# A change to a kernel

A Trainium2 kernel in raw Bass. Each change is traced through the code before it is run; then its result is given, and at the end why.

## The kernel

This version passes the check below. Parts that the changes do not touch are left out, as marked.

~~~python
import concourse.bass as bass
from concourse import mybir
from concourse.alu_op_type import AluOpType as ALU
from contextlib import ExitStack
def flamingo(nc, x, ctx_kv, g_xattn, g_ffn, Wq, bq, Wk, bk, Wv, bv, Wo, bo, w_router, w1, w2, w3, out):
    f32, f32r, i32, bf16 = mybir.dt.float32, mybir.dt.float32r, mybir.dt.int32, mybir.dt.bfloat16
    ACT, AX = mybir.ActivationFunctionType, mybir.AxisListType
    B, SQ, EMB = x.shape
    SK = ctx_kv.shape[2]
    HEADS, HD = 16, EMB // 16
    KC = 3
    KW = SK // KC
    P = 128
    DC = EMB // P
    PAIRS = HEADS // 2
    SKP = SK + 1
    QW = 2 * SQ
    KQ = SKP + QW
    LN_EPS = 1e-5
    ONE_ROW = 96
    NSLOT = 3
    NX = 16
    GB = 4
    NG = B // GB
    NE, _, F = w1.shape
    TOK = B * SQ
    TOP = 2
    FC = (F + P - 1) // P
    TILES = TOP * TOK // P + NE - 1
    PER_E = TOK // P
    ROWS = (NE * PER_E + NE) * P
    EARLY, SNAP = 28, 4
    TW = 64
    NS = 3
    NXG, NY = 6, 4
    NI, NIS, GATE = 16, 8, 19
    xn_dram = nc.dram_tensor("xn_scratch", (TOK + P, EMB), f32, kind="Internal").ap()
    table = nc.dram_tensor("slot_table", (ROWS, 2), i32, kind="Internal").ap()
    ctx = ExitStack()
    late = ExitStack()
    with ctx, late:
        def sb(name, shape, dt=f32):
            return ctx.enter_context(nc.sbuf_tensor(name, shape, dt))
        def sem(name):
            return ctx.enter_context(nc.semaphore(name))
# ... lines 46 to 61 left out
        KLO, QHI, KHI, QLO = 0, SKP, KQ, KQ + SKP
        v_sb = sb("v_sb", [KW, NSLOT, KC, HEADS, HD + 1])
        negmax = sb("negmax", [SQ, 2, 2, 4])
        negmax_t = sb("negmax_t", [8, 2, SQ], f32r)
        NP = 14
# ... lines 67 to 69 left out
        lg = sb("lg", [SQ, 2, GB, NE])
# ... lines 71 to 74 left out
        both = sb("both", [SQ, GB, NE], bf16)
# ... lines 76 to 82 left out
        before, ones = sb("before", [SQ, SQ], bf16), sb("ones", [SQ, SQ], bf16)
# ... lines 84 to 87 left out
        n_tiles, n_rest, ct_a, ct_b, n_gap = (sb(n, [1, NE]) for n in ("n_tiles", "n_rest", "ct_a", "ct_b", "n_gap"))
# ... lines 89 to 91 left out
        e_idx, s_idx, w_idx = (sb(n, [1, TW], i32) for n in ("e_idx", "s_idx", "w_idx"))
# ... lines 93 to 99 left out
        split = late.enter_context(nc.sbuf_tensor("split", [P, 2, DC, 2 * KQ], f32r))
        stack = late.enter_context(nc.sbuf_tensor("stack", [ONE_ROW + 1, NSLOT, PAIRS, KQ], f32r))
        ctx_l, ctx_h = (late.enter_context(nc.sbuf_tensor(n, [P, NSLOT, DC, SKP], f32r)) for n in ("ctx_l", "ctx_h"))
        ctx_raw = late.enter_context(nc.sbuf_tensor("ctx_raw", [P, DC, SK], f32))
        probs = late.enter_context(nc.sbuf_tensor("probs", [KW, NP, 4 * SQ], f32))
        late.close()
        w3_lo, w3_hi = sb("w3_lo", [P, NE, F]), sb("w3_hi", [P, NE, F])
        w2_sb = sb("w2_sb", [P, FC, NE, EMB])
# ... lines 108 to 112 left out
        ps = ctx.enter_context(nc.psum_tensor("ps", [P, 8, 512], f32))
        WARM = 56
        MAXB, EXPB, PVB, BA, BB_, BC = 0, 2, 4, 5, 6, 7
        XTB, AB, BB, HTB, YB = 0, 1, 2, 3, 4
# ... lines 117 to 119 left out
        s_w2h, s_w2l, s_htl = sem("s_w2h"), sem("s_w2l"), sem("s_htl")
# ... lines 121 to 136 left out
        s_max_ps, s_max, s_nm_ps, s_nm_t = (sem(n) for n in ("s_max_ps", "s_max", "s_nm_ps", "s_nm_t"))
# ... lines 138 to 142 left out
        s_xn2, s_xn2_ps, s_xn2_t, s_lg_ps, s_lg = (sem(n) for n in ("s_xn2", "s_xn2_ps", "s_xn2_t", "s_lg_ps", "s_lg"))
        s_xn2st = [sem(f"s_xn2st{n}") for n in range(GB)]
        s_wr_ps, s_wr_t = sem("s_wr_ps"), sem("s_wr_t")
        s_shift, s_rexp, s_both, s_cum, s_rank = (sem(n) for n in ("s_shift", "s_rexp", "s_both", "s_cum", "s_rank"))
# ... lines 147 to 150 left out
        s_tot, s_map = sem("s_tot"), sem("s_map")
        s_w13, s_w2 = sem("s_w13"), sem("s_w2")
# ... lines 153 to 157 left out
        FIRST, LAST = -3, B
        MAX_IN = (0, 1, 2, 3, 5, 7, 9, 10)
        MAP_AT = [(GB * SNAP + n, k) for n, k in ((8, 2), (8, 5), (9, 1), (9, 2), (9, 5), (11, 2), (11, 5), (12, 2), (12, 5), (13, 1), (13, 2), (13, 5))]
        SPLIT, PARTS = 4, 13
        SPARE = 32 * DC + 16 * (B - GB * (SNAP + 1))
        LG, RK, CT = 384, 400, 440
        UNITS = [list(range(n, n + GB)) for n in range(0, B, GB)]
        NU = len(UNITS)
        def routed_in(i):
            if i == B - 1:
                return NU - 2
            return (i - 6) // GB if i >= 6 and (i - 6) % GB == 0 and (i - 6) // GB < NU - 2 else None
        def settled_in(i):
            return (i - 7) // GB if i >= 7 and (i - 7) % GB == 0 and (i - 7) // GB < NU - 2 else None
        def placed_before(u):
            return TOP * sum(len(UNITS[n]) for n in range(u % 2, u, 2))
        def placed(n, g):
            return 16 * TOP * sum(len(UNITS[u]) for u in range(g, n, 2))
        def wait(eng, s, v):
            if v > 0:
                eng.wait_ge(s, v)
        def place_of(n):
            return (n - B) % NSLOT
        def max_banks(c, t):
            if c == 0 and t % 2:
                return EXPB, EXPB + 1
            return (BB_, BC) if c == B - 1 and t in (3, 5) else (MAXB, MAXB + 1)
        def stacked(n):
            return 256 * (n // NSLOT + 1) - (96 if n % NSLOT == 0 else 0)
        def live(n):
            return n if 0 <= n < B else None
        def raw_of(b):
            return ctx_raw[:, :, :] if b >= NSLOT else staged[1][:, DC * SK * b:DC * SK * b + DC * SK].rearrange("p (c s) -> p c s", c=DC)
        def w2_parts(e):
            n = F - P * (FC - 1)
            return [tuple(w[:, 0:FC - 1, e, :] for w in (w2_sb, w2_h, w2_l)), tuple(w[0:n, FC - 1, e, :] for w in (w2_sb, w2_h, w2_l))]
        def xrow(n):
            return xa[:, n % NX, :]
        def bc_e(ap):
            return ap.rearrange("p (b o) -> p b o", o=1).broadcast_to([SQ, GB, NE])
        def bc_b(ap):
            return ap.rearrange("p (o e) -> p o e", o=1).broadcast_to([SQ, GB, NE])
        block = ctx.enter_context(nc.Block())
        @block.sync
        def _(sp):
            def load_ctx(b):
                if b > NSLOT:
                    sp.wait_ge(s_clo, b)
                sp.dma_start(raw_of(b), ctx_kv[b, :, :].rearrange("(c p) s -> p c s", p=P)).then_inc(s_ctx[b % NSLOT], 16)
            def load_x(g):
                if g >= 4:
                    wait(sp, s_xn2, GB * (g - 3))
                    for n in range(GB):
                        wait(sp, s_x2st[n], 16 * (g - 3))
                sp.dma_start(xa[:, GB * g % NX:GB * g % NX + GB, :], x[GB * g:GB * g + GB, :, :].rearrange("b q d -> q b d")).then_inc(s_x[g % 4], 16)
# ... lines 213 to 215 left out
            sp.dma_start(wk_raw, Wk.rearrange("(k p) n -> p k n", p=P)).then_inc(s_wk, 16)
            sp.dma_start(bq_sb[:, :], bq.rearrange("(k p) -> p k", p=P), allow_slow_non_contiguous=True).then_inc(s_wq, 16)
            sp.dma_start(bk_sb[:, :], bk.rearrange("(k p) -> p k", p=P), allow_slow_non_contiguous=True).then_inc(s_wk, 16)
            sp.dma_start(wv_raw, Wv.rearrange("(k p) n -> p k n", p=P)).then_inc(s_wv, 16)
            load_ctx(1)
            load_ctx(2)
            def store_x2(b):
                wait(sp, s_st2, b + 1)
                sp.dma_start(out[SQ * b:SQ * b + SQ, :], xrow(b)).then_inc(s_x2st[b % GB], 16)
            def store_xn2(r):
                if r == GB * (SNAP + 1):
                    sp.wait_ge(s_spare, SPARE)
                sp.wait_ge(s_xn2 if r < B - 1 else s_xn2_end, min(r + 1, B - 1) if r < B - 1 else 1)
                sp.dma_start(xn_dram[SQ * r:SQ * r + SQ, :], xn2[:, r % GB, :]).then_inc(s_xn2st[r % GB], 16)
            def load_idx(t):
                at = sp.value_load(s_idx[0:1, t:t + 1], min_val=0, max_val=ROWS // P - 1)
                wait(sp, s_idx_in[t % NIS], 16 * (t // NIS))
                sp.dma_start(idx[:, t % NI, :], table.rearrange("(t p) c -> t p c", p=P)[bass.ds(at, 1), :, :].rearrange("t p c -> p (t c)")
                             ).then_inc(s_idx_in[t % NIS], 16)
            for i in range(FIRST, LAST + 1):
                s, a = live(i + 2), live(i + 3)
                if i == LAST - 2:
                    sp.wait_ge(s_map, 1)
                    for g in range(2):
                        sp.wait_ge(s_scat[g], placed(SNAP + 1, g))
                    sp.sem_inc(s_met_sp, 1)
                if a is not None and NSLOT - 1 <= a < B - 1:
# ... lines 243 to 248 left out
                    def from_high(g):
                        rows, pr = slice(32 * g, 32 * g + 32), slice(DC * g, DC * g + DC)
                        sp.dma_start(dst[0:32, pr, 0:SKP], src[rows, :, KHI:KHI + SKP]).then_inc(s_stack[s % NSLOT], 16)
                        sp.dma_start(dst[0:32, pr, SKP:KQ], src[rows, :, QHI:QHI + QW]).then_inc(s_stack[s % NSLOT], 16)
                    def from_low(g):
                        rows, pr = slice(32 * g, 32 * g + 32), slice(DC * g, DC * g + DC)
                        sp.dma_start(dst[32:64, pr, :], src[rows, :, KLO:KLO + KQ]).then_inc(s_stack[s % NSLOT], 16)
                        sp.dma_start(dst[64:96, pr, :], src[rows, :, KHI:KHI + KQ]).then_inc(s_stack[s % NSLOT], 16)
# ... lines 257 to 289 left out
                for n in (2 * i - 6, 2 * i - 5) if 3 <= i < 8 else (i + 2,) if 8 <= i < 14 else ():
                    sp.dma_start(w1_sb[:, n // NE, n % NE, :], w1[n % NE, P * (n // NE):P * (n // NE) + P, :]).then_inc(s_w13, 16)
                if i >= 7 and i % GB == 3 and (i + 9) // GB < NG:
                    load_x((i + 9) // GB)
                if i == LAST - 2:
                    sp.wait_ge(s_stack[(B - 1) % NSLOT], stacked(B - 1))
                    sp.wait_ge(s_w13, 16 * DC * NE)
                    for e in range(NE):
                        sp.dma_start(w3_lo[:, e, :], w3[e, 0:P, :]).then_inc(s_w13, 16)
                    sp.wait_ge(s_exp_ps, 12 * (B - 2) + 6)
                    sp.wait_ge(s_nmrow[0][(B - 1) % NSLOT], 32 * ((B - 1) // NSLOT + 1))
                    for e in range(NE):
                        if e == 3:
                            sp.wait_ge(s_exp_ps, 12 * (B - 1))
                        sp.dma_start(w3_hi[:, e, :], w3[e, P:2 * P, :]).then_inc(s_w13, 16)
                    for t in range(4):
                        load_idx(t)
                if i == LAST - 1:
                    sp.wait_ge(s_nmrow[1][(B - 1) % NSLOT], 32 * ((B - 1) // NSLOT + 1))
                    for c in range(FC):
                        n = min(P, F - P * c)
                        sp.dma_start(w2_sb[0:n, c, :, :], w2[:, P * c:P * c + n, :].rearrange("e p d -> p e d")).then_inc(s_w2, 16)
                    for t in range(4, NI):
                        load_idx(t)
            store_xn2(B - 2)
            store_x2(B - 1)
            store_xn2(B - 1)
            for t in range(TILES):
                sp.wait_ge(s_add[t % NIS], 16 * (t // NIS + 1))
                sp.sem_inc(s_done, 1)
                if t + NI < EARLY:
                    load_idx(t + NI)
                if t == GATE:
                    sp.wait_ge(s_map, 2)
                    for g in range(2):
# ... lines 325 to 331 left out
        def _(gp):
# ... lines 333 to 352 left out
            gp.wait_ge(s_msk, 1)
            def nm_rows(c, half):
                wait(gp, s_nm_t, 2 * c + half + 1)
                wait(gp, s_exp_ps, 12 * (c - NSLOT + 1))
                gp.sem_inc(s_met_gp, 1)
                dst = stack[ONE_ROW:ONE_ROW + 1, place_of(c), 4 * half:4 * half + 4, :].bitcast(f32)
                for h in range(2):
                    gp.dma_start(dst[:, :, SKP + SQ * h:SKP + SQ * h + SQ],
                                 negmax_t[4 * h:4 * h + 4, half, :].bitcast(f32)).then_inc(s_nmrow[half][c % NSLOT], 16)
            def stack_first():
                src, dst = split[:, 0, :, :].bitcast(f32), stack[:, place_of(0), :, :].bitcast(f32)
# ... lines 364 to 374 left out
            def place(u, j, k):
                gp.wait_ge(s_slots, u + 1)
                gp.sem_inc(s_met_gp, 1)
                gp.indirect_dma_start(table, bass.IndirectOffsetOnAxis(ap=slots_i[:, u % 2, GB * k + j:GB * k + j + 1], axis=0),
                                      pay[:, UNITS[u][j], k, :], None).then_inc(s_scat[u % 2], 16)
            def ctx_low(a):
                gp.wait_ge(s_chi, a + 1)
                gp.wait_ge(s_clo, a)
                gp.tensor_tensor(ctx_l[:, a % NSLOT, :, 0:SK], raw_of(a),
                                 ctx_h[:, a % NSLOT, :, 0:SK].bitcast(f32), ALU.subtract).then_inc(s_clo, 1)
            def queries(a):
                gp.wait_ge(s_q_raw, a + 1)
# ... lines 387 to 457 left out
            def stored(n_batches):
                for n in range(GB):
                    gp.wait_ge(s_xn2st[n], 16 * (n_batches // GB))
                    gp.wait_ge(s_x2st[n], 16 * (n_batches // GB))
                gp.sem_inc(s_met_gp, 1)
            def gather(t):
                gp.wait_ge(s_idx_in[t % NIS], 16 * (t // NIS + 1))
                wait(gp, s_xg_ps, t - NXG + 1)
                gp.sem_inc(s_met_gp, 1)
                gp.indirect_dma_start(xg[:, t % NXG, :], None, xn_dram, bass.IndirectOffsetOnAxis(ap=idx[:, t % NI, 0:1], axis=0)
                                      ).then_inc(s_xg[t % NXG], 16)
            def add(t):
                if t > 0:
                    done = gp.value_load(w_idx[0:1, t:t + 1], min_val=1, max_val=TILES)
                    gp.wait_ge(s_done, done)
                gp.wait_ge(s_y, t + 1)
                gp.sem_inc(s_met_gp, 1)
                gp.indirect_dma_start(out, bass.IndirectOffsetOnAxis(ap=idx[:, t % NI, 0:1], axis=0), y[:, t % NY, :], None,
                                      compute_op=ALU.add).then_inc(s_add[t % NIS], 16)
            AHEAD = 4
# ... lines 478 to 492 left out
        def _(act):
            def load_x(g):
                act.dma_start(xa[:, GB * g:GB * g + GB, :], x[GB * g:GB * g + GB, :, :].rearrange("b q d -> q b d")).then_inc(s_x[g], 16)
            def load_out_weights(g):
                for m in range(2):
                    act.dma_start(wo_sb[64 * g + 32 * m:64 * g + 32 * m + 32, :, :],
                                  Wo.rearrange("(m k g r) n -> m g r k n", m=2, k=2, g=2)[m, g, :, :, :]).then_inc(s_wo, 16)
                    act.dma_start(bv_col[64 * g + 32 * m:64 * g + 32 * m + 32, :],
                                  bv.rearrange("(m k g r) -> m g r k", m=2, k=2, g=2)[m, g, :, :], allow_slow_non_contiguous=True).then_inc(s_bv, 16)
            act.dma_start(gates_in[:, 0:1], g_xattn.rearrange("(a b) -> a b", a=1).broadcast_to([SQ, 1])).then_inc(s_gate, 16)
            act.dma_start(gates_in[:, 1:2], g_ffn.rearrange("(a b) -> a b", a=1).broadcast_to([SQ, 1])).then_inc(s_gate, 16)
# ... lines 504 to 506 left out
            def root1(g):
                act.wait_ge(s_half1, g + 1)
                act.activation(lnv1[:, :], half1[:, :], ACT.Ln, scale=-2.0).then_inc(s_ln1, 1)
                act.wait_ge(s_ln1, g + 1)
                act.activation(lnr1[:, :], lnv1[:, :], ACT.Exp, scale=-0.5).then_inc(s_rs1, 1)
            def turned(t):
                act.wait_ge(s_xg_ps, t + 1)
                wait(act, s_b, t - NS + 1)
                act.activation(xg_t[:, t % NS, :, :], ps[:, XTB, 0:DC * P], ACT.Copy).then_inc(s_xg_t, 1)
            def root2(r):
                act.wait_ge(s_half2, r + 1)
                act.activation(lnv2[:, :], half2[:, :], ACT.Ln, scale=-2.0).then_inc(s_ln2, 1)
                act.wait_ge(s_ln2, r + 1)
                act.activation(lnr2[:, :], lnv2[:, :], ACT.Exp, scale=-0.5).then_inc(s_rs2, 1)
            def route_exp(u):
                act.wait_ge(s_shift, u + 1)
                act.activation(r_exp[:, :], r_exp[:, :], ACT.Exp).then_inc(s_rexp, 1)
            def value_out(s, ch, bank):
                act.wait_ge(s_v_ps, KC * s + ch + 1)
                if ch == 0:
                    wait(act, s_pv, 4 * (s - NSLOT + 1))
                act.activation(v_sb[:, s % NSLOT, ch, :, 0:HD], ps[0:KW, bank, 0:EMB].rearrange("p (h d) -> p h d", d=HD), ACT.Copy).then_inc(s_v, 1)
            def ctx_high(a):
                act.wait_ge(s_ctx[a % NSLOT], 16 * (a // NSLOT + 1))
                wait(act, s_v_ps, KC * (a - NSLOT + 1))
                act.activation(ctx_h[:, a % NSLOT, :, 0:SK], raw_of(a), ACT.Copy).then_inc(s_chi, 1)
            act.wait_ge(s_x[0], 16)
            load_out_weights(0)
# ... lines 535 to 539 left out
            def step(i):
# ... lines 541 to 543 left out
                for k in range(12):
# ... lines 545 to 550 left out
                    if k == 10 and r is not None:
                        act.wait_ge(s_xn2_ps, r + 1)
                        wait(act, s_lg_ps, r - GB + 1)
                        act.activation(xn2_t[:, r % GB, :, :], ps[:, BC, 0:DC * SQ], ACT.Copy).then_inc(s_xn2_t, 1)
                    if b is not None:
# ... lines 556 to 572 left out
                    if k == 3 and a is not None:
                        act.wait_ge(s_xn_ps, a + 1)
                        wait(act, s_q_ps, a)
                        act.activation(xn_t[:, :, :], ps[:, BB_, P:P + DC * SQ], ACT.Copy).then_inc(s_xn_t, 1)
                    if k in ((7, 9) if i == FIRST else (4, 9)) and a is not None:
                        m = k // 9
                        act.wait_ge(s_k_ps, DC * a + m + 1)
                        if a >= 2:
                            act.wait_ge(s_stack[(a - 2) % NSLOT], stacked(a - 2))
                        act.activation(split[:, a % 2, m, KHI:KHI + SK], ps[:, BB_ if m else BC, 0:SK], ACT.Identity, bias=bk_sb[:, m:m + 1]).then_inc(s_khi, 1)
                    if k == 6 and a is not None:
                        act.wait_ge(s_q_ps, a + 1)
# ... lines 585 to 607 left out
                    if k == 10 and i == B - 1:
                        turned(0)
            def negmax_out(c, half, bank):
                act.wait_ge(s_nm_ps, 2 * c + half + 1)
                if c > 0:
                    act.wait_ge(s_nmrow[half][(c - 1) % NSLOT], 32 * ((c - 1) // NSLOT + 1))
                act.activation(negmax_t[:, half, :], ps[0:8, bank, 0:SQ], ACT.Copy).then_inc(s_nm_t, 1)
            def third_batch():
                value_out(0, 2, BC)
                act.wait_ge(s_xn_ps, 3)
                act.activation(xn_t[:, :, :], ps[:, BB_, P:P + DC * SQ], ACT.Copy).then_inc(s_xn_t, 1)
                act.wait_ge(s_q_ps, 3)
                act.wait_ge(s_qhi, 2)
# ... lines 621 to 625 left out
                for m in range(DC):
                    act.wait_ge(s_k_ps, 2 * DC + m + 1)
                    act.activation(split[:, 0, m, KHI:KHI + SK], ps[:, BB_ if m else BC, 0:SK], ACT.Identity, bias=bk_sb[:, m:m + 1]).then_inc(s_khi, 1)
            for i in range(FIRST, LAST):
                step(i)
# ... lines 631 to 634 left out
            def attention_out(e):
                act.wait_ge(s_pv, 4 * e + 4)
                act.wait_ge(s_ot_ps, e)
                act.activation(pv_t[:, :, :], ps[:, PVB, 0:4 * SQ], ACT.Copy).then_inc(s_pv_t, 1)
            def out_turned(e):
                act.wait_ge(s_on_ps, e + 1)
                act.wait_ge(s_o_ps, e)
                act.activation(o_t[:, :, :], ps[:, BA, 0:DC * SQ], ACT.Copy).then_inc(s_o_t, 1)
            def norm_turned(r):
                act.wait_ge(s_xn2_ps, r + 1)
                act.wait_ge(s_lg_ps, r - GB + 1)
                act.activation(xn2_t[:, r % GB, :, :], ps[:, BC, 0:DC * SQ], ACT.Copy).then_inc(s_xn2_t, 1)
            root2(B - 2)
            route_exp(NU - 2)
            for t in range(TILES + 1):
# ... lines 650 to 655 left out
                if t > 0:
                    act.wait_ge(s_h_ps, t)
                    wait(act, s_y_ps, t - 1)
                    if t - 1 < PARTS:
                        act.activation(h_t[:, :, :], ps[:, HTB, 0:FC * P], ACT.Copy).then_inc(s_h_t, 1)
                    else:
                        act.activation(ht_h[:, :, :], ps[:, HTB, 0:FC * P].rearrange("p (c q) -> p c q", c=FC), ACT.Copy).then_inc(s_h_t, 1)
                if 0 <= t - SPLIT < NE:
                    if t == SPLIT:
                        act.wait_ge(s_pv, 4 * B)
                        act.wait_ge(s_w2, 16 * FC)
                    for raw, high, low in w2_parts(t - SPLIT):
                        act.activation(high, raw, ACT.Copy).then_inc(s_w2h, 1)
# ... lines 669 to 674 left out
                if t == 1:
                    out_turned(B - 1)
                if t == 2:
                    act.preload_act_table_set("natural_log_exp_and_others")
                    root2(B - 1)
                if t == 4:
                    act.preload_act_table_set("natural_log_exp_and_others")
                    route_exp(NU - 1)
        @block.vector
        def _(dve):
            chain = [0]
            def link(ins):
                chain[0] += 1
                ins.then_inc(s_link, 1)
                dve.wait_ge(s_link, chain[0])
            def ctx_low(a):
                dve.wait_ge(s_chi, a + 1)
                dve.tensor_tensor(ctx_l[:, a, :, 0:SK], raw_of(a), ctx_h[:, a, :, 0:SK].bitcast(f32),
                                  ALU.subtract).then_inc(s_clo, 1)
            def weight_low(raw, low, high, n):
                dve.wait_ge(s_whi, n)
                dve.tensor_tensor(low[:, :, :], raw, high[:, :, :].bitcast(f32), ALU.subtract).then_inc(s_wlo, 1)
            def rows_of(g, rows):
                dve.wait_ge(s_x[g % 4], 16 * (g // 4 + 1))
                for n in rows:
                    last = dve.bn_stats(st1[:, n, :], xrow(GB * g + n))
                link(last)
                for n in rows:
                    last = dve.bn_aggr(mv1[:, g % 2, n, :], st1[:, n, :])
                if GB - 1 in rows:
                    link(last)
                    halve1(g)
            def halve1(g):
                dve.tensor_scalar(half1[:, :], mv1[:, g % 2, :, 1], LN_EPS, -0.5, ALU.add, ALU.mult).then_inc(s_half1, 1)
            def polish1(g):
                dve.wait_ge(s_rs1, g + 1)
                link(dve.tensor_tensor(lnt1[:, :], lnr1[:, :], lnr1[:, :], ALU.mult))
                link(dve.tensor_tensor(lnt1[:, :], lnt1[:, :], half1[:, :], ALU.mult))
                dve.scalar_tensor_tensor(out=rstd1[:, g % 2, :], in0=lnt1[:, :], scalar=1.5, in1=lnr1[:, :], op0=ALU.add,
                                         op1=ALU.mult).then_inc(s_rstd1, 1)
                dve.wait_ge(s_rstd1, g + 1)
            def polish2(r):
                dve.wait_ge(s_rs2, r + 1)
                link(dve.tensor_tensor(lnt2[:, :], lnr2[:, :], lnr2[:, :], ALU.mult))
                link(dve.tensor_tensor(lnt2[:, :], lnt2[:, :], half2[:, :], ALU.mult))
                dve.scalar_tensor_tensor(out=rstd2[:, r % 2:r % 2 + 1], in0=lnt2[:, :], scalar=1.5, in1=lnr2[:, :], op0=ALU.add,
                                         op1=ALU.mult).then_inc(s_rstd2, 1)
# ... lines 722 to 728 left out
                def over_e(ap):
                    return ap.rearrange("p (b o) -> p b o", o=1).broadcast_to([SQ, n, NE])
                def over_b(ap):
                    return ap.rearrange("p (o e) -> p o e", o=1).broadcast_to([SQ, n, NE])
# ... lines 733 to 798 left out
            def step(i):
# ... lines 800 to 803 left out
                for k in range(12):
# ... lines 805 to 825 left out
                        dve.wait_ge(s_rsum, e + 1)
                        wait(dve, s_on_ps, e)
                        dve.tensor_tensor(o_nat[:, :].rearrange("p (h d) -> p h d", d=HD), heads[:, :, 0:HD],
                                          rsum[:, :].rearrange("p (h o) -> p h o", o=1).broadcast_to([SQ, HEADS, HD]), ALU.mult).then_inc(s_o_nat, 1)
                    if k == 10 and e is not None:
                        dve.wait_ge(s_o_ps, e + 1)
                        dve.wait_ge(s_xb, e + 1)
                        dve.scalar_tensor_tensor(out=xrow(e), in0=ps[0:SQ, BA, 0:EMB], scalar=tanh_g[:, 0:1], in1=xrow(e),
                                                 op0=ALU.mult, op1=ALU.add).then_inc(s_x2, 1)
                    if k in (5, 10) and a is not None:
                        m = k // 10
                        dve.wait_ge(s_khi, DC * a + m + 1)
                        dve.scalar_tensor_tensor(out=split[:, a % 2, m, KLO:KLO + SK], in0=ps[:, BB_ if m else BC, 0:SK], scalar=bk_sb[:, m:m + 1],
                                                 in1=split[:, a % 2, m, KHI:KHI + SK].bitcast(f32), op0=ALU.add,
                                                 op1=ALU.subtract).then_inc(s_klo, 1)
                    if k in MAX_IN and c is not None:
                        t = MAX_IN.index(k)
                        half, p4 = t // 4, t % 4
                        dve.wait_ge(s_max_ps, 8 * c + t + 1)
                        if p4 == 0:
                            wait(dve, s_nm_ps, 2 * c + half - 1)
                        m1, m2 = max_banks(c, t)
                        dve.tensor_reduce(negmax[:, half, :, p4], ps[0:SQ, m1:m2 + 1, 0:SK], axis=AX.X, op=ALU.max, negate=True).then_inc(s_max, 1)
                    if k == 10 and e is not None:
                        dve.wait_ge(s_x2, e + 1)
                        dve.bn_stats(st2[:, :], xrow(e)).then_inc(s_st2, 1)
                    if k == 5 and i == -1:
                        dve.wait_ge(s_tanh, 1)
                        dve.wait_ge(s_bo, 16)
                        link(dve.tensor_scalar(bo_gated[:, :], bo_sb, tanh_g[:, 0:1], None, ALU.mult))
                        dve.wait_ge(s_bv, 64)
                        for n in range(DC):
                            last = dve.tensor_scalar(o_t[:, n, :], head_rows[:, 0:1].broadcast_to([P, SQ]), 0.0, bv_col[:, n:n + 1], ALU.mult, ALU.add)
                        last.then_inc(s_bvb, 1)
                    if k == 9 and i == -1:
                        dve.wait_ge(s_bo_ps, 1)
                        dve.scalar_tensor_tensor(out=bo_gated[:, :], in0=ps[0:SQ, BA, 0:EMB], scalar=tanh_g[:, 0:1], in1=bo_gated[:, :],
                                                 op0=ALU.mult, op1=ALU.add).then_inc(s_bog, 1)
                    if k == 1 and r is not None:
                        polish2(r)
                    if k == 5 and i % GB == 0 and 1 <= i // GB + 1 < NG:
                        polish1(i // GB + 1)
                    if i == -2 and k == 8:
                        rows_of(1, (0, 1))
                    if i == -1 and k == 11:
                        rows_of(1, (2, 3))
                    if i >= 0 and i % GB == 1 and (i + 7) // GB < NG and k == 1:
                        rows_of((i + 7) // GB, (0, 1))
                    if i >= 0 and i % GB == 3 and (i + 5) // GB < NG and k in (1, 2):
                        rows_of((i + 5) // GB, (k + 1,))
                    if k == 11 and e is not None:
                        dve.wait_ge(s_st2, e + 1)
                        wait(dve, s_xn2, e - 1)
                        link(dve.bn_aggr(mv2[:, e % 2, :], st2[:, :]))
                        dve.tensor_scalar(half2[:, :], mv2[:, e % 2, 1:2], LN_EPS, -0.5, ALU.add, ALU.mult).then_inc(s_half2, 1)
                    if k == 11 and i == GB * SNAP + 7:
                        dve.wait_ge(s_tot, 1)
                        link(dve.tensor_copy(n_rest[:, :], ps[0:1, BB_, CT:CT + NE]))
                    if (i, k) in MAP_AT:
                        early_map(MAP_AT.index((i, k)))
                    if k == 11 and r is not None:
                        dve.wait_ge(s_lg_ps, r + 1)
                        dve.tensor_copy(lg[:, r // GB % 2, r % GB, :], ps[0:SQ, BB_, LG:LG + NE]).then_inc(s_lg, 1)
                    if routed is not None and k == (2 if i == B - 1 else 1):
                        dve.wait_ge(s_lg, GB * routed + GB)
                        route(routed, 0)
                    if routed is not None and k == (5 if i == B - 1 else 2):
                        route(routed, 1)
                    if routed is not None and k == 5:
                        route(routed, 6)
                    if i == B - 1 and k == 8:
                        route(routed, 2)
                    if routed is not None and k == 11:
                        route(routed, 3)
                    if settled is not None and k == 1:
                        route(settled, 2)
                    if settled is not None and k == 5:
                        route(settled, 4)
# ... lines 904 to 906 left out
                if i == -2:
                    for m in range(DC):
                        dve.wait_ge(s_khi, 2 * DC + m + 1)
                        dve.scalar_tensor_tensor(out=split[:, 0, m, KLO:KLO + SK], in0=ps[:, BB_ if m else BC, 0:SK], scalar=bk_sb[:, m:m + 1],
                                                 in1=split[:, 0, m, KHI:KHI + SK].bitcast(f32), op0=ALU.add, op1=ALU.subtract).then_inc(s_klo, 1)
                if i == 2:
                    dve.wait_ge(s_iota, 1)
# ... lines 914 to 919 left out
            def counted(of, limits):
                counts = of.rearrange("p (e o) -> p e o", o=1).broadcast_to([1, NE, PER_E])
                link(dve.tensor_tensor(n_cmp[:, :, :], counts, limits[:, :].rearrange("p (o n) -> p o n", o=1).broadcast_to([1, NE, PER_E]), ALU.is_gt))
            def partial(src, part):
                old, new = (ct_a, ct_b) if part % 2 else (ct_b, ct_a)
                if part == 0:
                    link(dve.tensor_copy(ct_a[:, :], src[:, :]))
                else:
                    d = 1 << part - 1
                    dve.tensor_copy(new[:, 0:d], old[:, 0:d])
                    link(dve.tensor_tensor(new[:, d:NE], old[:, d:NE], old[:, 0:NE - d], ALU.add))
            def summed(src):
                for part in range(4):
                    partial(src, part)
                return ct_b
            def over_t(ap, n):
                return ap.rearrange("p (o e) -> p o e", o=1).broadcast_to([1, n, NE])
            def compared(ends, n, at):
                link(dve.tensor_tensor(e_cmp[:, 0:n, :], over_t(ends, n), at[:, 0:n].rearrange("p (t o) -> p t o", o=1).broadcast_to([1, n, NE]), ALU.is_le))
            def scaled(out, factors, n):
                link(dve.tensor_tensor(out[:, 0:n, :], e_cmp[:, 0:n, :], over_t(factors, n), ALU.mult))
            def added(out, parts, n):
                link(dve.tensor_reduce(out[:, 0:n], parts[:, 0:n, :], axis=AX.X, op=ALU.add))
            def early_map(part):
                n = EARLY
                if part == 0:
                    counted(n_rest[:, :], floors)
                    link(dve.tensor_reduce(n_tiles[:, :], n_cmp[:, :, :], axis=AX.X, op=ALU.add))
                if part in (1, 2):
                    partial(n_tiles, 2 * part - 2)
                    partial(n_tiles, 2 * part - 1)
                if part == 3:
                    link(dve.tensor_scalar(taken_c[:, :], ct_b[:, :], float(EARLY), None, ALU.min))
                    dve.memset(taken[:, NE:NE + 1], 0.0)
                if part == 4:
                    dve.tensor_copy(taken[:, 0:1], taken_c[:, 0:1])
                    link(dve.tensor_tensor(taken[:, 1:NE], taken_c[:, 1:NE], taken_c[:, 0:NE - 1], ALU.subtract))
                    link(dve.tensor_scalar(n_gap[:, :], taken[:, 0:NE], -1.0, float(PER_E), ALU.mult, ALU.add))
                if part == 5:
                    compared(taken_c[:, :], n, tile_no)
                if part == 6:
                    added(e_tile, e_cmp, n)
                    dve.tensor_copy(e_idx[:, 0:n], e_tile[:, 0:n])
                if part == 7:
                    scaled(e_mul, n_gap[:, :], n)
                if part == 8:
                    added(s_tile, e_mul, n)
                if part == 9:
                    scaled(e_mul, taken[:, 0:NE], n)
                    link(dve.tensor_tensor(s_tile[:, 0:n], s_tile[:, 0:n], tile_no[:, 0:n], ALU.add))
                if part == 10:
                    added(w_tile, e_mul, n)
                    dve.tensor_copy(s_idx[:, 0:n], s_tile[:, 0:n])
                if part == 11:
                    link(dve.tensor_scalar(w_tile[:, 0:n], w_tile[:, 0:n], 1.0, None, ALU.max))
                    dve.tensor_copy(w_idx[:, 0:n], w_tile[:, 0:n]).then_inc(s_map, 1)
            def late_map(part):
                rest = TILES - EARLY
                if part == 0:
                    dve.wait_ge(s_tot, 2)
                    counted(ps[0:1, BC, 0:NE], thresh)
                    link(dve.tensor_reduce(n_tiles[:, :], n_cmp[:, :, :], axis=AX.X, op=ALU.add))
# ... lines 982 to 993 left out
                if part == 2:
# ... lines 995 to 1003 left out
                    dve.tensor_copy(s_idx[:, EARLY:TILES], s_tile[:, 0:rest])
                    dve.tensor_copy(w_idx[:, EARLY:TILES], w_tile[:, 0:rest]).then_inc(s_map, 1)
            def heads_out(e):
                dve.wait_ge(s_ot_ps, e + 1)
                heads = ps[0:SQ, BA, :].rearrange("p (h c) -> p h c", c=32)
                dve.reciprocal(rsum[:, :], heads[:, :, HD]).then_inc(s_rsum, 1)
                dve.wait_ge(s_rsum, e + 1)
                dve.wait_ge(s_on_ps, e)
                dve.tensor_tensor(o_nat[:, :].rearrange("p (h d) -> p h d", d=HD), heads[:, :, 0:HD],
                                  rsum[:, :].rearrange("p (h o) -> p h o", o=1).broadcast_to([SQ, HEADS, HD]), ALU.mult).then_inc(s_o_nat, 1)
            def residual(e):
                dve.wait_ge(s_o_ps, e + 1)
                dve.wait_ge(s_xb, e + 1)
                dve.scalar_tensor_tensor(out=xrow(e), in0=ps[0:SQ, BA, 0:EMB], scalar=tanh_g[:, 0:1], in1=xrow(e),
                                         op0=ALU.mult, op1=ALU.add).then_inc(s_x2, 1)
                dve.wait_ge(s_x2, e + 1)
                dve.bn_stats(st2[:, :], xrow(e)).then_inc(s_st2, 1)
                dve.wait_ge(s_st2, e + 1)
                dve.wait_ge(s_xn2, e - 1)
                link(dve.bn_aggr(mv2[:, e % 2, :], st2[:, :]))
                dve.tensor_scalar(half2[:, :], mv2[:, e % 2, 1:2], LN_EPS, -0.5, ALU.add, ALU.mult).then_inc(s_half2, 1)
            def last_norm(r):
                polish2(r)
                dve.wait_ge(s_rstd2, r + 1)
                dve.wait_ge(s_xn2_ps, r - GB + 1)
                dve.wait_ge(s_xn2st[r % GB], 16 * (r // GB))
                dve.tensor_scalar(xn2[:, r % GB, :], xrow(r), mv2[:, r % 2, 0:1], rstd2[:, r % 2:r % 2 + 1], ALU.subtract, ALU.mult).then_inc(s_xn2_end, 1)
            def take_logits(r):
                dve.wait_ge(s_lg_ps, r + 1)
                dve.tensor_copy(lg[:, r // GB % 2, r % GB, :], ps[0:SQ, BB_, LG:LG + NE]).then_inc(s_lg, 1)
            for i in range(FIRST, LAST):
                step(i)
            polish2(B - 2)
            for t in range(TILES + 1):
                if t == 2:
                    residual(B - 1)
                if t - 1 >= PARTS:
                    dve.wait_ge(s_h_t, t)
                    dve.tensor_tensor(ht_l[:, :, :], ps[:, HTB, 0:FC * P].rearrange("p (c q) -> p c q", c=FC), ht_h[:, :, :].bitcast(f32),
                                      ALU.subtract).then_inc(s_htl, 1)
                if t < TILES:
                    dve.wait_ge(s_silu, t + 1)
# ... lines 1046 to 1055 left out
                if t == 3:
                    take_logits(B - 1)
                    dve.wait_ge(s_lg, B)
                    route(NU - 1, 0)
                if t > 0:
# ... lines 1061 to 1083 left out
        def _(pe):
# ... lines 1085 to 1087 left out
            def exps(b, k):
# ... lines 1089 to 1091 left out
                if k == 0 and b == 0:
                    pe.wait_ge(s_max, 8)
                if k % 6 == 0:
                    pe.wait_ge(s_nmrow[k // 6][b % NSLOT], 32 * (b // NSLOT + 1))
# ... lines 1096 to 1131 left out
            def value_proj(s, ch, bank):
                for j, (c, w) in enumerate(((ctx_h, wv_h), (ctx_l, wv_h), (ctx_h, wv_l))):
                    for n in range(DC):
                        last = pe.matmul(ps[0:KW, bank, 0:EMB], c[:, s % NSLOT, n, KW * ch:KW * ch + KW], w[:, n, :],
                                         start=(j + n == 0), stop=(j + n == DC + 1))
                last.then_inc(s_v_ps, 1)
            def key_proj(a, m, bank):
                for j, (w, c) in enumerate(((wk_h, ctx_h), (wk_l, ctx_h), (wk_h, ctx_l))):
                    for n in range(DC):
                        last = pe.matmul(ps[:, bank, 0:SKP], w[:, n, P * m:P * m + P], c[:, a % NSLOT, n, :],
                                         start=(j + n == 0), stop=(j + n == DC + 1))
                last.then_inc(s_k_ps, 1)
            def negmax_turn(c, half, bank):
                pe.wait_ge(s_max, 8 * c + 4 * half + 4)
                pe.transpose(ps[0:8, bank, 0:SQ], negmax[:, half, :, :].rearrange("p a b -> p (a b)"), ident[0:SQ, 0:SQ]).then_inc(s_nm_ps, 1)
            def turn2(r, bank):
                for m in range(DC):
                    last = pe.transpose(ps[:, bank, SQ * m:SQ * m + SQ], xn2[:, r % GB, P * m:P * m + P], ident[0:SQ, 0:SQ])
                last.then_inc(s_xn2_ps, 1)
            def logits(r, bank, col):
                pe.wait_ge(s_xn2_t, r + 1)
                for m in range(DC):
                    last = pe.matmul(ps[0:SQ, bank, col:col + NE], xn2_t[:, r % GB, m, :], wr_t[:, m, :], start=(m == 0), stop=(m == DC - 1))
                last.then_inc(s_lg_ps, 1)
            def ranks(u, bank):
                n = len(UNITS[u])
# ... lines 1158 to 1171 left out
            def step(i):
# ... lines 1173 to 1176 left out
                for k in range(12):
                    if k == 1 and (a is not None or b is not None):
                        if i >= 3:
                            pe.wait_ge(s_lg, i - 2)
                            if settled_in(i) is not None:
                                pe.wait_ge(s_slot, settled_in(i) + 1)
# ... lines 1183 to 1281 left out
                    if k == 9 and r is not None:
# ... lines 1283 to 1289 left out
                        if i == B - 2:
                            pe.wait_ge(s_max, 8 * (B - 1) + 6)
                        turn2(r, BC)
                    if k == 9 and e is not None:
# ... lines 1294 to 1299 left out
                    if k == 10 and i == B - 1:
                        pe.wait_ge(s_max, 8 * B)
                        turn_rows(0)
                    if k == 11 and s is not None:
# ... lines 1304 to 1308 left out
                    if k == 11 and r is not None:
# ... lines 1310 to 1313 left out
                        else:
                            pe.wait_ge(s_lg, i - 2)
                        if routed is not None:
                            ranks(routed, BB_)
                        logits(r, BB_, LG)
                        if i == GB * SNAP + 7:
                            pe.wait_ge(s_cum, SNAP + 1)
                            pe.matmul(ps[0:1, BB_, CT:CT + NE], ones[:, 0:1], cum[:, SNAP % 2, :], start=True, stop=True).then_inc(s_tot, 1)
            def turn_rows(t):
                pe.wait_ge(s_xg[t % NXG], 16 * (t // NXG + 1))
                wait(pe, s_xg_t, t)
                for k in range(DC):
                    last = pe.transpose(ps[:, XTB, P * k:P * k + P], xg[:, t % NXG, P * k:P * k + P], ident[:, :])
                last.then_inc(s_xg_ps, 1)
# ... lines 1328 to 1350 left out
            def attention_out(e):
                pe.wait_ge(s_x2, e)
                pe.wait_ge(s_pv_t, e + 1)
                for g in range(4):
                    last = pe.transpose(ps[0:SQ, BA, P * g:P * g + P], pv_t[:, g, :], ident[:, :])
                last.then_inc(s_ot_ps, 1)
            def out_turned(e):
                pe.wait_ge(s_o_nat, e + 1)
                for m in range(DC):
                    last = pe.transpose(ps[:, BA, SQ * m:SQ * m + SQ], o_nat[:, P * m:P * m + P], ident[0:SQ, 0:SQ])
                last.then_inc(s_on_ps, 1)
            def out_proj(e):
                pe.wait_ge(s_o_t, e + 1)
                for n in range(DC):
                    last = pe.matmul(ps[0:SQ, BA, 0:EMB], o_t[:, n, :], wo_sb[:, n, :], start=(n == 0), stop=(n == DC - 1))
                last.then_inc(s_o_ps, 1)
            def total():
                pe.wait_ge(s_cum, NU)
                pe.matmul(ps[0:1, BC, 0:NE], ones[:, 0:1], cum[:, (NU - 1) % 2, :], start=True, stop=True).then_inc(s_tot, 1)
            pe.wait_ge(s_map, 1)
            pe.wait_ge(s_hpad, 1)
            def inner(t, w, bank, e, s):
                for k in range(DC):
                    last = pe.matmul(ps[:, bank, 0:F], xg_t[:, t % NS, k, :], w[k][:, bass.ds(e, 1), :].rearrange("p e f -> p (e f)"),
                                     start=(k == 0), stop=(k == DC - 1))
                last.then_inc(s, 1)
            e_m = None
            for t in range(TILES + 1):
                o, m, x1 = t - 1, t, t + 1
                e_o = e_m
                if m < TILES:
                    e_m = pe.value_load(e_idx[0:1, m:m + 1], min_val=0, max_val=NE - 1)
                    if m == 0:
                        pe.wait_ge(s_w13, 16 * DC * NE)
                    pe.wait_ge(s_xg_t, m + 1)
                    wait(pe, s_silu, m)
                    inner(m, (w1_sb[:, 0], w1_sb[:, 1]), AB, e_m, s_a)
                if o >= 0:
                    pe.wait_ge(s_h, o + 1)
                    wait(pe, s_h_t, o)
                    wait(pe, s_htl, o - PARTS)
                    for c in range(FC):
                        last = pe.transpose(ps[:, HTB, P * c:P * c + P], h[:, P * c:P * c + P], ident[:, :])
                    last.then_inc(s_h_ps, 1)
                if t == 2:
                    out_proj(B - 1)
                if t == 3:
                    pe.wait_ge(s_xn2_t, B - 1)
                    pe.wait_ge(s_xn2_end, 1)
                    turn2(B - 1, BC)
                if t == 5:
                    pe.wait_ge(s_x2, B)
                    ranks(NU - 1, BA)
# ... lines 1404 to 1420 left out
                if t == 1:
                    out_turned(B - 1)
                    pe.wait_ge(s_slot, NU - 1)
                    pe.wait_ge(s_lg, B - 2)
                    logits(B - 2, BB_, LG)
                if t == 3:
                    pe.wait_ge(s_lg, B - 1)
                    logits(B - 1, BB_, LG)
                if o >= 0:
                    if o == 0:
                        pe.wait_ge(s_w2, 16 * FC)
                        pe.wait_ge(s_pv_t, B)
                    pe.wait_ge(s_h_t, o + 1)
                    wait(pe, s_y, o)
                    if o == PARTS:
                        pe.wait_ge(s_w2l, 2 * NE)
                    wait(pe, s_htl, o - PARTS + 1)
                    terms = ((h_t, w2_sb),) if o < PARTS else ((ht_h, w2_h), (ht_h, w2_l), (ht_l, w2_h))
                    for j, (ht, w) in enumerate(terms):
                        for c in range(FC):
                            n = min(P, F - P * c)
                            last = pe.matmul(ps[:, YB, 0:EMB], ht[0:n, c, :], w[0:n, c, bass.ds(e_o, 1), :].rearrange("p e d -> p (e d)"),
                                             start=(j + c == 0), stop=(j == len(terms) - 1 and c == FC - 1))
                    last.then_inc(s_y_ps, 1)
_INS = ['x', 'ctx_1024', 'g_xattn', 'g_ffn', 'L0_xattn_Wq', 'L0_xattn_bq', 'L0_xattn_Wk', 'L0_xattn_bk', 'L0_xattn_Wv',
        'L0_xattn_bv', 'L0_xattn_Wo', 'L0_xattn_bo', 'L0_ffn_w_router', 'L0_ffn_w1', 'L0_ffn_w2', 'L0_ffn_w3']
def kernel(**inputs):
    import numpy as np
    import concourse.bacc as bacc
    from concourse.bass_utils import run_bass_kernel_spmd
    nc = bacc.Bacc("TRN2", target_bir_lowering=False, num_devices=1)
    arrays, args = {}, []
    for name in _INS:
        a = inputs[name]
        if name == 'ctx_1024':
# ... lines 1456 to 1458 left out
        args.append(nc.dram_tensor(f"in_{name}_dram", a.shape, mybir.dt.from_np(a.dtype), kind="ExternalInput").ap())
    b, q, d = inputs['x'].shape
    args.append(nc.dram_tensor("out_0_dram", (b * q + 128, d), mybir.dt.float32, kind="ExternalOutput").ap())
# ... lines 1462 to 1465 left out
~~~

## The check

Each version is built for the chip and then run in the instruction-level simulator with its race detector on. The run must end, and the outputs must be finite and agree with the reference within bounds. A version can fail by a data race, a semaphore race, a deadlock, NaN or inf, wrong values, a read of memory that it has not written, or a refusal by the build. The simulator fills memory that was never written with NaN and refuses most reads of bytes that still belong to an earlier tile.

## Change 1, to the kernel above

~~~diff
--- before.py
+++ after.py
@@ -302,11 +302,12 @@
                         if e == 3:
                             sp.wait_ge(s_exp_ps, 12 * (B - 1))
                         sp.dma_start(w3_hi[:, e, :], w3[e, P:2 * P, :]).then_inc(s_w13, 16)
+                    sp.dma_start(w2_sb[:, 0, :, :], w2[:, 0:P, :].rearrange("e p d -> p e d")).then_inc(s_w2, 16)
                     for t in range(4):
                         load_idx(t)
                 if i == LAST - 1:
                     sp.wait_ge(s_nmrow[1][(B - 1) % NSLOT], 32 * ((B - 1) // NSLOT + 1))
-                    for c in range(FC):
+                    for c in range(1, FC):
                         n = min(P, F - P * c)
                         sp.dma_start(w2_sb[0:n, c, :, :], w2[:, P * c:P * c + n, :].rearrange("e p d -> p e d")).then_inc(s_w2, 16)
                     for t in range(4, NI):
@@ -687,6 +688,13 @@
                 chain[0] += 1
                 ins.then_inc(s_link, 1)
                 dve.wait_ge(s_link, chain[0])
+            def maximum(c, t):
+                half, p4 = t // 4, t % 4
+                dve.wait_ge(s_max_ps, 8 * c + t + 1)
+                if p4 == 0:
+                    wait(dve, s_nm_ps, 2 * c + half - 1)
+                m1, m2 = max_banks(c, t)
+                dve.tensor_reduce(negmax[:, half, :, p4], ps[0:SQ, m1:m2 + 1, 0:SK], axis=AX.X, op=ALU.max, negate=True).then_inc(s_max, 1)
             def ctx_low(a):
                 dve.wait_ge(s_chi, a + 1)
                 dve.tensor_tensor(ctx_l[:, a, :, 0:SK], raw_of(a), ctx_h[:, a, :, 0:SK].bitcast(f32),
@@ -838,14 +846,8 @@
                         dve.scalar_tensor_tensor(out=split[:, a % 2, m, KLO:KLO + SK], in0=ps[:, BB_ if m else BC, 0:SK], scalar=bk_sb[:, m:m + 1],
                                                  in1=split[:, a % 2, m, KHI:KHI + SK].bitcast(f32), op0=ALU.add,
                                                  op1=ALU.subtract).then_inc(s_klo, 1)
-                    if k in MAX_IN and c is not None:
-                        t = MAX_IN.index(k)
-                        half, p4 = t // 4, t % 4
-                        dve.wait_ge(s_max_ps, 8 * c + t + 1)
-                        if p4 == 0:
-                            wait(dve, s_nm_ps, 2 * c + half - 1)
-                        m1, m2 = max_banks(c, t)
-                        dve.tensor_reduce(negmax[:, half, :, p4], ps[0:SQ, m1:m2 + 1, 0:SK], axis=AX.X, op=ALU.max, negate=True).then_inc(s_max, 1)
+                    if k in MAX_IN and c is not None and (k > 0 or c == 0):
+                        maximum(c, MAX_IN.index(k))
                     if k == 10 and e is not None:
                         dve.wait_ge(s_x2, e + 1)
                         dve.bn_stats(st2[:, :], xrow(e)).then_inc(s_st2, 1)
@@ -873,6 +875,11 @@
                         rows_of((i + 7) // GB, (0, 1))
                     if i >= 0 and i % GB == 3 and (i + 5) // GB < NG and k in (1, 2):
                         rows_of((i + 5) // GB, (k + 1,))
+                    if k == 11 and r is not None:
+                        dve.wait_ge(s_lg_ps, r + 1)
+                        dve.tensor_copy(lg[:, r // GB % 2, r % GB, :], ps[0:SQ, BB_, LG:LG + NE]).then_inc(s_lg, 1)
+                    if k == 11 and i >= -1 and live(i + 2) is not None:
+                        maximum(i + 2, 0)
                     if k == 11 and e is not None:
                         dve.wait_ge(s_st2, e + 1)
                         wait(dve, s_xn2, e - 1)
@@ -883,9 +890,6 @@
                         link(dve.tensor_copy(n_rest[:, :], ps[0:1, BB_, CT:CT + NE]))
                     if (i, k) in MAP_AT:
                         early_map(MAP_AT.index((i, k)))
-                    if k == 11 and r is not None:
-                        dve.wait_ge(s_lg_ps, r + 1)
-                        dve.tensor_copy(lg[:, r // GB % 2, r % GB, :], ps[0:SQ, BB_, LG:LG + NE]).then_inc(s_lg, 1)
                     if routed is not None and k == (2 if i == B - 1 else 1):
                         dve.wait_ge(s_lg, GB * routed + GB)
                         route(routed, 0)
@@ -1374,17 +1378,21 @@
                     last = pe.matmul(ps[:, bank, 0:F], xg_t[:, t % NS, k, :], w[k][:, bass.ds(e, 1), :].rearrange("p e f -> p (e f)"),
                                      start=(k == 0), stop=(k == DC - 1))
                 last.then_inc(s, 1)
-            e_m = None
+            e_m, e_next = None, pe.value_load(e_idx[0:1, 0:1], min_val=0, max_val=NE - 1)
             for t in range(TILES + 1):
                 o, m, x1 = t - 1, t, t + 1
                 e_o = e_m
                 if m < TILES:
-                    e_m = pe.value_load(e_idx[0:1, m:m + 1], min_val=0, max_val=NE - 1)
+                    e_m = e_next
                     if m == 0:
                         pe.wait_ge(s_w13, 16 * DC * NE)
                     pe.wait_ge(s_xg_t, m + 1)
                     wait(pe, s_silu, m)
                     inner(m, (w1_sb[:, 0], w1_sb[:, 1]), AB, e_m, s_a)
+                    if x1 < TILES:
+                        if x1 == EARLY:
+                            pass
+                        e_next = pe.value_load(e_idx[0:1, x1:x1 + 1], min_val=0, max_val=NE - 1)
                 if o >= 0:
                     pe.wait_ge(s_h, o + 1)
                     wait(pe, s_h_t, o)
@@ -1434,9 +1442,10 @@
                     wait(pe, s_y, o)
                     if o == PARTS:
                         pe.wait_ge(s_w2l, 2 * NE)
-                    wait(pe, s_htl, o - PARTS + 1)
                     terms = ((h_t, w2_sb),) if o < PARTS else ((ht_h, w2_h), (ht_h, w2_l), (ht_l, w2_h))
                     for j, (ht, w) in enumerate(terms):
+                        if j == 2:
+                            pe.wait_ge(s_htl, o - PARTS + 1)
                         for c in range(FC):
                             n = min(P, F - P * c)
                             last = pe.matmul(ps[:, YB, 0:EMB], ht[0:n, c, :], w[0:n, c, bass.ds(e_o, 1), :].rearrange("p e d -> p (e d)"),
~~~

### Trace

1. The diff, in order.
 - SP: the load of `w2_sb[:, 0]` moves from the `i == LAST - 1` block to `i == LAST - 2`; `s_w2` is still incremented FC times.
 - DVE: a helper `maximum(c, t)` reduces PSUM into `negmax` and increments `s_max`.
 - DVE: for t = 0 and c > 0 the reduction moves from k = 0 of step c-1 to k = 11 of step c-2.
 - DVE: the `lg` copy (bank BB_, columns LG) moves ahead of `maximum`, of `bn_aggr`, and of the `n_rest` copy (bank BB_, columns CT).
 - PE: `e_idx` is loaded one tile ahead as `e_next`; the x1 == EARLY branch holds only `pass`.
 - PE: the `s_htl` wait moves inside the loop, to j == 2.

2. The w2 load. Does an early chunk 0 break a count? Readers use `pe.wait_ge(s_w2, 16 * FC)` and `act.wait_ge(s_w2, 16 * FC)`. One early plus FC-1 late DMAs give 16·FC, so only the full total releases a reader.
 Does it land on live bytes? `w2_sb` lies in space that `late` gave back (split, stack and others). The load follows `sp.wait_ge(s_exp_ps, 12 * (B - 1))`, so `stack` slots 0 and 1 (batches B-3 and B-2 by `place_of`) have been read by exps. It no longer follows `s_nmrow[1]` of B-1. Whether chunk 0 reaches slot 2 depends on shapes that are not printed, so this remains open.

3. The helper's body. The five removed statements return in `maximum` with their waits: `s_max_ps` at 8c+t+1, and `s_nm_ps` at 2c+half-1 for p4 = 0. For t = 0 and half = 0 that second wait is 2c-1, meaning batch c-1's first half has been transposed out of `negmax[:, 0]`. PE's `negmax_turn` increments it, so the WAR on `negmax` stays closed.

4. Trips of the moved t = 0. Step -2: `k > 0 or c == 0` keeps c = 0 from losing its reduction, since c = 0 is excluded from the k = 11 path by `i >= -1`. Step -1, k = 11: `maximum(1, 0)`. Step 0, k = 0: skipped for c = 1. Last: i = B-3 gives c = B-1; i = B-2 has `live(B)` = None. Each c gets t = 0 once, in t order, so the `s_max` counts 8c+4·half+4 keep their meaning.
 Can DVE now wait on something PE issues only after a later DVE result? `half2` for e now follows the wait on `s_max_ps` 8(i+2)+1. PE's maxes call and ACT's `root2` placement are in left-out parts of step, so a cycle is neither shown nor excluded.

5. The `lg` copy. Normal step, say i = 10: PE at k = 11 issues `logits(r, BB_, LG)`, which increments `s_lg_ps`; DVE waits `s_lg_ps` r+1, copies, and increments `s_lg`. PE's next guard on the bank is `pe.wait_ge(s_lg, i - 2)` at k = 1 of the next step. Taking the copy earlier in k = 11 is harmless here; `bn_aggr` and `half2` touch other tensors.

6. The special step is i = GB·SNAP+7 = 23. PE at k = 11 runs `logits(r, BB_, LG)`, then `pe.wait_ge(s_cum, SNAP + 1)`, then `pe.matmul(ps[0:1, BB_, CT:CT + NE], ...).then_inc(s_tot, 1)`. This is a second PE write to bank BB_ after the `s_lg_ps` increment. What keeps DVE's `lg` read out of it?
 Before the change, DVE at k = 11 ran `dve.wait_ge(s_tot, 1)` and the `n_rest` copy first, and only then the `lg` copy. The `s_tot` wait therefore preceded both reads of the bank.
 After the change, the `lg` copy comes first and waits only for `s_lg_ps` r+1. That increment comes from the last logits matmul, so it can fire before the CT matmul has run.

7. Does any other line order that pair? PE waits on `s_cum` at 5 between the two writes. For it to protect the copy, the fifth increment would have to come after the copy on DVE. The old order needed `s_tot`, and hence `s_cum` 5, before DVE reached the `lg` copy at all, otherwise the old version would have stalled. So that increment does not depend on the copy. No `s_lg` wait for this r stands between logits and the CT matmul; the printed `pe.wait_ge(s_lg, i - 2)` precedes logits and covers earlier batches. The pair is unordered.

8. Do disjoint columns save it? LG..LG+NE starts at 384 and CT at 440. The Trainium skill's PSUM page says that a TensorE write and a VectorE read of one bank in the same 32-partition quadrant collide even at disjoint columns, raising PSUM_COLLISION with wrong read data. The matmul writes partition 0 and the copy reads partitions 0 to SQ-1; both include quadrant 0. The remedy there is semaphore ordering by bank, and the `s_tot` wait now comes after the read.

9. `e_next`. The first load follows `pe.wait_ge(s_map, 1)`, which covers `e_idx[0:EARLY]`. At t = 27, x1 = 28 reads `e_idx[28]`, written by `late_map` ahead of the second `s_map` increment, and the branch has only `pass`. Does another chain order it? At t = 26 PE waited `s_h` 26. If DVE issues `late_map` before the h that gives that increment, in-order DVE completion covers the write. The call site is left out; `GATE = 19` suggests it is early, without proving it. The last tile has x1 = TILES and skips the load; `e_o = e_m` still takes the old tile's expert.

10. `s_htl`. `ht_l` appears only in the third term, j = 2, and the wait there has value o-PARTS+1 ≥ 1 whenever three terms exist. The reuse of HTB keeps `wait(pe, s_htl, o - PARTS)`. `ht_h` is covered by `s_h_t` at o+1. This one is sound.

11. Weighing. The printed lines establish one fault: at step 23 the `lg` read of bank BB_ lost the `s_tot` wait that put it after PE's CT matmul, leaving a PSUM bank conflict that nothing orders. The `e_idx[28]` read is a possible second fault of the same kind. The address of `w2_sb` chunk 0 and a possible cycle around the early `maximum` are undecided. The forecast is a data race reported for bank BB_.

Verdict before the run: it fails with a data race (chance of passing: 24 in 100).

### Result

The version failed with a data race.

~~~text
PsumBankConflict: PSUM bank conflict (core 0): DVE READ(ps) and the earlier PE WRITE(ps) both use PSUM bank 6, partitions 0-31, and nothing orders them: the earlier instruction is PE instruction #3452 and engine DVE is only synchronized with PE instructions through #3451.
Prior Instruction I-15417 :  PE Matmult wait:S[s_cum]>=5 out=[dt.float32@ps_set+3512:[[4096, 1], [1, 8]]] in=[dt.bfloat16@cum_set:[[16, 112], [1, 8]], dt.bfloat16@ones_set:[[112, 112], [1, 1]]] start_tensor_calc=True stop_tensor_calc=True tile_size=(128, 32) tile_position=(0, 0)  update:S[s_tot]++1
Current Instruction I-9415 : DVE TensorCopy wait:S[s_lg_ps]>=22 out=[dt.float32@lg_set+40:[[64, 112], [1, 8]]] in=[dt.float32@ps_set+3456:[[4096, 112], [1, 8]]]  update:S[s_lg]++1
~~~

## Trying a fix

Step 6 found it: PE #3452, waiting `s_cum` >= 5, is the CT matmul on bank 6 (`BB_`); I-9415, waiting only `s_lg_ps` >= 22, is the early `lg` copy. That copy must follow `s_tot` 1. Step 9's early `e_idx[28]` load likewise needs `s_map` 2.

~~~diff
--- before.py
+++ after.py
@@ -877,4 +877,6 @@
                         rows_of((i + 5) // GB, (k + 1,))
                     if k == 11 and r is not None:
+                        if i == GB * SNAP + 7:
+                            dve.wait_ge(s_tot, 1)
                         dve.wait_ge(s_lg_ps, r + 1)
                         dve.tensor_copy(lg[:, r // GB % 2, r % GB, :], ps[0:SQ, BB_, LG:LG + NE]).then_inc(s_lg, 1)
@@ -1392,5 +1394,5 @@
                     if x1 < TILES:
                         if x1 == EARLY:
-                            pass
+                            pe.wait_ge(s_map, 2)
                         e_next = pe.value_load(e_idx[0:1, x1:x1 + 1], min_val=0, max_val=NE - 1)
                 if o >= 0:
~~~

At step 23 `s_tot` 1 puts the copy after PE's last write to the bank. That matmul waits only for `s_cum` 5, which did not depend on this copy in the passing order, so a cycle is unlikely. SP already waits for `s_map` 2 at tile 19, so PE's wait at tile 27 should be met. The early `w2_sb` chunk may still land on live bytes; that layout is not printed and is the main remaining risk. Chance of passing: 64 in 100.

The patched version failed with a data race.

~~~text
PsumBankConflict: PSUM bank conflict (core 0): DVE READ(ps) and the earlier PE WRITE(ps) both use PSUM bank 6, partitions 0-31, and nothing orders them: the earlier instruction is PE instruction #3463 and engine DVE is only synchronized with PE instructions through #3454. Two engines may not access one 2048-byte PSUM bank within the same 32-partition quadrant at the same time, reads included and whether or not their bytes overlap (here partitions 0-7 on PE and 0-0 on DVE): the bank is one single-ported RAM per partition and the hardware does not arbitrate. On trn2 the NEFF runs to completion and NRT reports TRAINIUM_NC_ERROR_TYPE_PSUM_COLLISION (NRT_EXEC_COMPLETED_WITH_ERR, code 1004), a colliding read can return corrupted data and a colliding Activation or DVE write is mostly dropped; measured for every pairing of a PE write, an Activation read or write and a DVE read or write in one block, clean across quadrants and across banks. Order the two with a semaphore wait, or put them on different banks. (neuron-cc's scheduler fences such pairs, in a pass concourse does not run; Tile seri
~~~

### A second try, on top of the first

The first cause held, but its patch fell short: the conflict at PE #3452 is gone and a second result of the same reorder shows. The message is cut before any instruction lines. A DVE read of partition 0 of bank 6 fits the `n_rest` copy; a PE write of partitions 0-7, #3463, is likely `negmax_turn`, whose call is left out. Once the `lg` copy followed the `n_rest` copy, so PE's `s_lg` >= i - 2, 22 at step 24, covered both. The change moved the `lg` copy ahead, so `s_lg` 22 now releases PE while `n_rest` is still unread. Hence the `n_rest` copy must precede the `lg` copy again; `maximum` can stay early.

~~~diff
--- before.py
+++ after.py
@@ -879,4 +879,5 @@
                         if i == GB * SNAP + 7:
                             dve.wait_ge(s_tot, 1)
+                            link(dve.tensor_copy(n_rest[:, :], ps[0:1, BB_, CT:CT + NE]))
                         dve.wait_ge(s_lg_ps, r + 1)
                         dve.tensor_copy(lg[:, r // GB % 2, r % GB, :], ps[0:SQ, BB_, LG:LG + NE]).then_inc(s_lg, 1)
@@ -888,7 +889,4 @@
                         link(dve.bn_aggr(mv2[:, e % 2, :], st2[:, :]))
                         dve.tensor_scalar(half2[:, :], mv2[:, e % 2, 1:2], LN_EPS, -0.5, ALU.add, ALU.mult).then_inc(s_half2, 1)
-                    if k == 11 and i == GB * SNAP + 7:
-                        dve.wait_ge(s_tot, 1)
-                        link(dve.tensor_copy(n_rest[:, :], ps[0:1, BB_, CT:CT + NE]))
                     if (i, k) in MAP_AT:
                         early_map(MAP_AT.index((i, k)))
~~~

The read of `n_rest` now completes, through `link`, before the `lg` copy raises `s_lg` to 22, so PE's guard at step 24 covers both reads again. The copy still runs once, ahead of every `early_map` part, and `s_link` counts stay in step because `chain` grows with each call. No new wait value appears. The early `w2_sb` load remains unproven, since the overlap with released tiles rests on unprinted shapes. Chance of passing: 70 in 100.

The patched version passed the check.

The run confirms the restored order: the patch cures both bank conflicts and keeps every other move, though at step 23 `maximum`, `bn_aggr` and `half2` now stand behind `s_tot`. It was not run on a chip. "PE's last write to the bank" holds only within step 23: #3463 writes it later. What the second try calls "still unread" is the CT columns of the bank; `n_rest` is where they are copied. Its message prints no instruction lines, so naming the `n_rest` copy rests on the bank, the partitions and the passing run. "needs `s_map` 2" guesses at a left-out call, as `negmax_turn` does; that wait may be surplus.

## Why change 1 failed

Two rules decide the case. By the Trainium skill's PSUM page, a TensorE write and a VectorE read in one bank and quadrant collide even at disjoint columns. Before the change, the `s_tot` wait written for the `n_rest` copy guarded the `lg` read as well.

The second is about release: an increment tells its waiter only of work that comes before it. In the old order the `lg` copy's increment of `s_lg` came after the `n_rest` copy, so PE's next guard on the bank covered both reads. A wait for `s_tot` alone mends the first read and leaves the second open. The `n_rest` copy can precede that increment, as in the patch that passed, or PE can wait for another increment that comes after the `n_rest` copy; the second try's "must precede" is too strict.

The page measures error status 1004 and wrong read data, so a run on a chip can go wrong whenever the two accesses overlap; this version was not run on one.

The trace in hindsight. The forecast was right. Steps 6 to 8 decided it: both PE writes, the lost `s_tot` guard, and the bank rule that makes disjoint columns no defence. Step 7's claim that the fifth `s_cum` increment cannot depend on the copy follows from the old order.

The trace missed the second half of the same reorder. Step 5 names PE's `s_lg` guard for a normal step, but no step asks at step 23 which reads that guard had covered; the first try missed it too.

One placement in step 4 is false: "Step -2: `k > 0 or c == 0` keeps c = 0". By step 1's "step c-1", the guard acts for c = 0 at step -1; at step -2 only `i >= -1` acts.

Steps 2, 4 and 9 left doubts on left-out lines or shapes. The patched version keeps the early `w2_sb` load and the early `maximum`, and the check accepts both, which proves nothing about a chip. Step 9's doubt was not settled by a failing run: the patched version adds an `s_map` wait that may not be needed.

To carry over. When a PSUM read is moved earlier on its engine, list the waits it passes over, including those written for another read, and check whether one of them ordered it after a later matmul into the same bank and quadrant, whatever the columns. Then list the reads it passes over, and check whether its own increment was what told the next writer that they were done.
